# Slot-credit counting for the row-max score banks and the attention output banks: semaphores pre-loaded by the Vector engine, with waits shifted to match

A Trainium2 kernel in raw Bass, reviewed for correctness before it was run.

## The reference

~~~python
import numpy as np
import jax
import jax.numpy as jnp
def _softmax(x, axis=-1):
    return jax.nn.softmax(x, axis=axis)
def _gelu(x):
    return jax.nn.gelu(x, approximate=True)
def _silu(x):
    return jax.nn.silu(x)
def _sigmoid(x):
    return jax.nn.sigmoid(x)
def _layernorm(x, axis=-1, eps=1e-05):
    m = jnp.mean(x, axis=axis, keepdims=True)
    v = jnp.var(x, axis=axis, keepdims=True)
    return (x - m) / jnp.sqrt(v + eps)
def _scatter_add(tgt, idx, src, axis=0):
    return tgt.at[idx].add(src)
def _segment_sum(src, seg, n):
    return jax.ops.segment_sum(src, seg, n)
kernel_name = 'mk_prb_d1_jaxref_r8_b21353'
def setup_inputs(seed: int=0):
    np.random.seed(seed)
    _w = jnp.asarray
    def _L0_attn_setup():
        import jax, jax.numpy as jnp
        import numpy as np
        import math
        N_EMBED = 256
        N_HEAD = 16
        HEAD_DIM = N_EMBED // N_HEAD // 2
        LAYER = 2
        LAMBDA_INIT = 0.8 - 0.6 * math.exp(-0.3 * (LAYER - 1))
        B, T = (2, 256)
        EPS = 1e-05
        def _causal_sdpa(q, k, v):
            Tq = q.shape[2]
            scale = 1.0 / math.sqrt(q.shape[-1])
            scores = jnp.einsum('bhqd,bhkd->bhqk', q, k) * scale
            mask = jnp.tril(jnp.ones((Tq, Tq), dtype=bool))
            scores = jnp.where(mask, scores, -jnp.inf)
            probs = jax.nn.softmax(scores, axis=-1)
            return jnp.einsum('bhqk,bhkv->bhqv', probs, v)
        key = jax.random.key(seed)
        ks = jax.random.split(key, 7)
        s = 1.0 / math.sqrt(N_EMBED)
        return {'x': jax.random.normal(ks[0], (B, T, N_EMBED), dtype=jnp.float32), 'Wqkv': jax.random.normal(ks[1], (N_EMBED, 3 * N_EMBED), dtype=jnp.float32) * s, 'Wproj': jax.random.normal(ks[2], (N_EMBED, N_EMBED), dtype=jnp.float32) * s, 'lambda_q1': jax.random.normal(ks[3], (HEAD_DIM,), dtype=jnp.float32) * 0.1, 'lambda_k1': jax.random.normal(ks[4], (HEAD_DIM,), dtype=jnp.float32) * 0.1, 'lambda_q2': jax.random.normal(ks[5], (HEAD_DIM,), dtype=jnp.float32) * 0.1, 'lambda_k2': jax.random.normal(ks[6], (HEAD_DIM,), dtype=jnp.float32) * 0.1}
    _L0_attn_in = _L0_attn_setup()
    def _L0_ffn_setup():
        import jax, jax.numpy as jnp
        import numpy as np
        BF16 = jnp.bfloat16
        E4M3 = jnp.float8_e4m3fn
        FEATURES = 256
        HIDDEN = 1024
        B, S = (4, 256)
        def _qdot(x, w, out_dtype=BF16):
            return jnp.dot(x.astype(E4M3), w.astype(E4M3), preferred_element_type=out_dtype)
        key = jax.random.key(seed)
        k1, k2, k3 = jax.random.split(key, 3)
        x = jax.random.normal(k1, (B, S, FEATURES), dtype=BF16)
        w_gating = jax.random.normal(k2, (2, FEATURES, HIDDEN), dtype=jnp.float32) / np.sqrt(FEATURES)
        w_linear = jax.random.normal(k3, (HIDDEN, FEATURES), dtype=jnp.float32) / np.sqrt(HIDDEN)
        return {'x': x, 'w_gating': w_gating, 'w_linear': w_linear}
    _L0_ffn_in = _L0_ffn_setup()
    _d = {'L0_attn_x': _L0_attn_in['x'], 'L0_attn_Wqkv': _L0_attn_in['Wqkv'], 'L0_attn_Wproj': _L0_attn_in['Wproj'], 'L0_attn_lambda_q1': _L0_attn_in['lambda_q1'], 'L0_attn_lambda_k1': _L0_attn_in['lambda_k1'], 'L0_attn_lambda_q2': _L0_attn_in['lambda_q2'], 'L0_attn_lambda_k2': _L0_attn_in['lambda_k2'], 'L0_ffn_w_gating': _L0_ffn_in['w_gating'], 'L0_ffn_w_linear': _L0_ffn_in['w_linear']}
    _x0 = _d['L0_attn_x']
    _d['L0_attn_x'] = jax.random.normal(jax.random.fold_in(jax.random.key(seed), 1), (1, 1024, 256), dtype=_x0.dtype)
    del _x0
    return _d
def reference(L0_attn_x, L0_attn_Wqkv, L0_attn_Wproj, L0_attn_lambda_q1, L0_attn_lambda_k1, L0_attn_lambda_q2, L0_attn_lambda_k2, L0_ffn_w_gating, L0_ffn_w_linear):
    def _L0_attn_ref(x, Wqkv, Wproj, lambda_q1, lambda_k1, lambda_q2, lambda_k2):
        import jax, jax.numpy as jnp
        import numpy as np
        import math
        N_EMBED = 256
        N_HEAD = 16
        HEAD_DIM = N_EMBED // N_HEAD // 2
        LAYER = 2
        LAMBDA_INIT = 0.8 - 0.6 * math.exp(-0.3 * (LAYER - 1))
        B, T = (2, 256)
        EPS = 1e-05
        def _causal_sdpa(q, k, v):
            Tq = q.shape[2]
            scale = 1.0 / math.sqrt(q.shape[-1])
            scores = jnp.einsum('bhqd,bhkd->bhqk', q, k) * scale
            mask = jnp.tril(jnp.ones((Tq, Tq), dtype=bool))
            scores = jnp.where(mask, scores, -jnp.inf)
            probs = jax.nn.softmax(scores, axis=-1)
            return jnp.einsum('bhqk,bhkv->bhqv', probs, v)
        Bx, Tx, Cfull = x.shape
        C = Cfull // 2
        qkv = x @ Wqkv
        q1, k1, q2, k2, v = jnp.split(qkv, [C, 2 * C, 3 * C, 4 * C], axis=-1)
        def heads(t, d):
            return t.reshape(Bx, Tx, N_HEAD, d).transpose(0, 2, 1, 3)
        q1, k1, q2, k2 = (heads(t, HEAD_DIM) for t in (q1, k1, q2, k2))
        v = heads(v, 2 * HEAD_DIM)
        lam = jnp.exp(jnp.dot(lambda_q1, lambda_k1)) - jnp.exp(jnp.dot(lambda_q2, lambda_k2)) + LAMBDA_INIT
        A1 = _causal_sdpa(q1, k1, v)
        A2 = _causal_sdpa(q2, k2, v)
        diff = A1 - lam * A2
        rms = jnp.sqrt(jnp.mean(diff * diff, axis=-1, keepdims=True) + EPS)
        diff = diff / rms
        diff = (1.0 - LAMBDA_INIT) * diff
        out = diff.transpose(0, 2, 1, 3).reshape(Bx, Tx, Cfull)
        return out @ Wproj
    def _L0_ffn_ref(x, w_gating, w_linear):
        import jax, jax.numpy as jnp
        import numpy as np
        BF16 = jnp.bfloat16
        E4M3 = jnp.float8_e4m3fn
        FEATURES = 256
        HIDDEN = 1024
        B, S = (4, 256)
        def _qdot(x, w, out_dtype=BF16):
            return jnp.dot(x.astype(E4M3), w.astype(E4M3), preferred_element_type=out_dtype)
        ff_gate = _qdot(x, w_gating[0])
        gate_value = jax.nn.gelu(ff_gate)
        ff1 = _qdot(x, w_gating[1])
        activations = gate_value * ff1
        outputs = _qdot(activations, w_linear)
        return outputs
    x = L0_attn_x
    xn = _layernorm(x, axis=-1)
    x = x + _L0_attn_ref(xn, L0_attn_Wqkv, L0_attn_Wproj, L0_attn_lambda_q1, L0_attn_lambda_k1, L0_attn_lambda_q2, L0_attn_lambda_k2) + _L0_ffn_ref(xn, L0_ffn_w_gating, L0_ffn_w_linear)
    return x
_drawn_inputs = setup_inputs
def setup_inputs(seed=0):
    import zlib
    import numpy as np
    out = dict(_drawn_inputs(seed))
    spreads = {}
    factors = {'L0_attn_lambda_k1': 41.885, 'L0_attn_lambda_q2': 6.881, 'L0_attn_lambda_k2': 4.014}
    for name, (base, spread) in spreads.items():
        noise = np.random.default_rng([zlib.crc32(name.encode()), seed]).standard_normal(out[name].shape)
        drawn = base * np.exp(spread * noise) if base else spread * noise
        out[name] = jnp.asarray(drawn.astype(out[name].dtype))
    for name, factor in factors.items():
        out[name] = (out[name] * factor).astype(out[name].dtype)
    return out
~~~

## The kernel before

This version passed the check below.

~~~python
import math
from contextlib import ExitStack
import concourse.bass as bass
from concourse import mybir
ALU = mybir.AluOpType
ACT = mybir.ActivationFunctionType
AX_X = mybir.AxisListType.X
F32 = mybir.dt.float32
BF16 = mybir.dt.bfloat16
FP8 = mybir.dt.float8e4
P = 128
T = 1024
C = 256
TB = T // P
KC = C // P
HEADS = 16
DK = 8
DV = 16
HG = 4
J = 4
BR = 2
HID = 1024
HC = HID // P
HALF = 512
NPART = 3
ROWS = NPART * NPART * DK
ROWS_M = ROWS + NPART
VW = 32
UNIT = 3 * HALF
LAG = 6
EPS = 1e-5
LAMBDA_INIT = 0.8 - 0.6 * math.exp(-0.3)
SCALE = 1.0 / math.sqrt(DK)
NEG = -3.0e38
PIECES = [
    [(0, 4, 0, 0), (3, 1, 384, 512), (1, 3, 128, 640), (0, 4, 512, 1024)],
    [(1, 4, 512, 0), (2, 4, 512, 512), (3, 4, 512, 1024)],
    [(2, 2, 256, 0), (6, 2, 768, 256), (7, 1, 896, 512), (5, 3, 640, 640), (4, 4, 512, 1024)],
]
DIAGONALS = [[(0, 512, 2), (640, 0, 1)], [], [(0, 256, 3), (640, 384, 2)]]
VALUE_ORDER = [(0, 0), (0, 3), (0, 2), (0, 1), (1, 0), (1, 1), (1, 2),
               (2, 0), (2, 4), (2, 3), (2, 2), (2, 1)]
STEPS = len(VALUE_ORDER)
LAST_OF_HALF = (7, 11)
class Own:
    def __init__(self, eng, sem):
        self.eng, self.sem, self.base, self.n = eng, sem, 0, 0
    def mark(self, ins):
        ins.then_inc(self.sem, 1)
        self.n += 1
    def wait(self):
        self.eng.wait_ge(self.sem, self.base + self.n)
    def step(self, ins):
        self.mark(ins)
        self.wait()
    def enter(self, i, per):
        self.entry, self.per = self.n, per
        self.base, self.n = i * per + self.entry, 0
    def leave(self, times):
        assert self.n == self.per, (self.n, self.per)
        self.base, self.n = 0, self.entry + times * self.per
def diff_attention_ffn_kernel(nc, x, w_qkv, w_proj, lq1, lk1, lq2, lk2, w_gating, w_linear, out):
    x_rows = x[0].rearrange("(b p) c -> p b c", p=P)
    out_rows = out[0].rearrange("(b p) c -> p b c", p=P)
    with ExitStack() as ctx:
        def sb(name, shape, dt):
            return ctx.enter_context(nc.sbuf_tensor(name, shape, dt))
        def sem(name):
            return ctx.enter_context(nc.semaphore(name))
        ps = ctx.enter_context(nc.psum_tensor("ps", [P, 8, HALF], F32))
        probs = sb("probs", [P, STEPS, UNIT], F32)
        arena = probs[:, :, :].rearrange("p s u -> p (s u)")
        taken = [0]
        def early(words):
            at = taken[0]
            taken[0] += words
            assert taken[0] <= STEPS * UNIT
            return arena[:, at:at + words]
        w_gate = early(2 * KC * HID).rearrange("p (g k h) -> p g k h", g=2, k=KC)
        w_lin = early(HC * C).rearrange("p (c n) -> p c n", c=HC)
        w_q = early(KC * 3 * C).rearrange("p (k n) -> p k n", k=KC)
        xn = early(TB * C).rearrange("p (b c) -> p b c", b=TB)
        parts = early(4 * NPART * T // 2).bitcast(BF16).rearrange("p (i a t) -> p i a t", i=4, a=NPART)
        hidden = sb("hidden", [P, HC, T], FP8)
        x_sb = sb("x_sb", [P, TB, C], F32)
        xn_t = sb("xn_t", [P, KC, T], F32)
        x8 = sb("x8", [P, KC, T], FP8)
        w_gate8 = sb("w_gate8", [P, 2, KC, HID], FP8)
        w_lin8 = sb("w_lin8", [P, HC, C], FP8)
        w_p = sb("w_p", [P, 2, C], F32)
        lam_in = sb("lam_in", [P, 4, DK], F32)
        lam_w = sb("lam_w", [P, 16], F32)
        lam_junk = sb("lam_junk", [P, 2, DK], F32)
        neg_lam = sb("neg_lam", [P, 1], F32)
        stats = sb("stats", [P, TB, 6], F32)
        mean_var = sb("mean_var", [P, TB, 2], F32)
        rstd = sb("rstd", [P, 3, TB], F32)
        ident = sb("ident", [P, P], F32)
        rest = sb("rest", [P, 2, HALF], F32)
        gated = sb("gated", [P, 2, HALF], BF16)
        ffn = sb("ffn", [P, 2, 2 * HALF], BF16)
        v_all = sb("v_all", [P, HG, TB, J * VW], F32)
        v_now = sb("v_now", [P, TB, J * VW], F32)
        q_st = sb("q_st", [P, BR, J, T], BF16)
        k_st = sb("k_st", [P, BR, J, T], BF16)
        causal = sb("causal", [P, T], BF16)
        max_junk = sb("max_junk", [P, 2, T], BF16)
        max_now = sb("max_now", [P, BR, TB, J], F32)
        max_all = sb("max_all", [P, TB, HG * BR * J], F32)
        max_rest = early(2 * T)[0:32, :].rearrange("p (a t) -> p a t", a=2)
        max_parts = sb("max_parts", [32, NPART, T], BF16)
        o_t = sb("o_t", [P, BR, 32, VW], F32)
        r_sum = sb("r_sum", [P, BR, 32], F32)
        attn = sb("attn", [P, BR, 32, DV], F32)
        diff_now = sb("diff_now", [P, 32, DV], F32)
        square = sb("square", [P, 32, DV], F32)
        ss_now = sb("ss_now", [P, 32], F32)
        diff = xn_t[:, :, :].rearrange("p k (b d) -> p (k b) d", d=DV).rearrange("p (g b) d -> p g b d", g=HG)
        ss = sb("ss", [P, HG, 32], F32)
        fin = arena[:, 0:2 * T].rearrange("p (b g d) -> p b g d", b=32, g=HG)
        out_t = arena[:, 2 * T:4 * T].rearrange("p (h t) -> p h t", h=2)
        y = arena[:, 4 * T:6 * T].rearrange("p (b c) -> p b c", b=TB)
        q_dram = nc.dram_tensor("q_parts", [BR, HEADS, NPART, DK, T], BF16, kind="Internal").ap()
        k_dram = nc.dram_tensor("k_parts", [BR, HEADS, NPART, NPART, DK, T], BF16, kind="Internal").ap()
        m_dram = nc.dram_tensor("m_parts", [HG * BR * J, NPART, T], BF16, kind="Internal").ap()
        x_in = [sem(f"x_in{b}") for b in range(TB)]
        wq_in, wg_in, wl_in, wp_in, lam_in_s = (sem(n) for n in (
            "wq_in", "wg_in", "wl_in", "wp_in", "lam_in_s"))
        ident_set, causal_set, ones_set, v_cleared, v_ones = (sem(n) for n in (
            "ident_set", "causal_set", "ones_set", "v_cleared", "v_ones"))
        dve_own, pool_own, act_own = sem("dve_own"), sem("pool_own"), sem("act_own")
        pool_went_on, dve_went_on = sem("pool_went_on"), sem("dve_went_on")
        var_ready, root_ready, xn_ready, xt_ready, xt_out, x8_ready = (sem(n) for n in (
            "var_ready", "root_ready", "xn_ready", "xt_ready", "xt_out", "x8_ready"))
        qk_ready, hi_ready, rest_ready, mid_ready, low_ready = (sem(n) for n in (
            "qk_ready", "hi_ready", "rest_ready", "mid_ready", "low_ready"))
        v_ready, v_out = sem("v_ready"), sem("v_out")
        parts_written = [sem("parts_written0"), sem("parts_written1")]
        w8_ready, up_ready, gelu_ready, hidden_ready, down_ready, ffn_out, res_ready = (sem(n) for n in (
            "w8_ready", "up_ready", "gelu_ready", "hidden_ready", "down_ready", "ffn_out", "res_ready"))
        dots_ready, lam_exp, lam_ready = sem("dots_ready"), sem("lam_exp"), sem("lam_ready")
        st_in = [sem("stack0_in"), sem("stack1_in")]
        row_scores, row_taken, max_ready, max_t, m_ready, m_written = (sem(n) for n in (
            "row_scores", "row_taken", "max_ready", "max_t", "m_ready", "m_written"))
        st2_in = [sem("stack0_in2"), sem("stack1_in2")]
        scores_ready, exp_done, masked = sem("scores_ready"), sem("exp_done"), sem("masked")
        o_ready = [sem("o_ready0"), sem("o_ready1")]
        o_taken = [sem("o_taken0"), sem("o_taken1")]
        v_set = [sem("v_set0"), sem("v_set1")]
        ms_ready, rms_ready, out_t_ready, y_ready, y_added, y_out = (sem(n) for n in (
            "ms_ready", "rms_ready", "out_t_ready", "y_ready", "y_added", "y_out"))
        block = ctx.enter_context(nc.Block())
        TENSORS = [("q", 0), ("k", 0), ("q", 1), ("k", 1)]
        FFN_ORDER = ([("up", 0, c) for c in range(HC)] + [("up", 1, 0), ("up", 1, 1), ("up", 1, 2), ("down", 0, 0)]
                     + [("up", 1, c) for c in range(3, HC)] + [("down", 1, 0)])
        def load_stack(sp, hg, br, arrived, with_max):
            heads = bass.ds(hg * J, J)
            for b in range(NPART):
                sp.dma_start(q_st[24 * b:24 * b + 24, br, :, :],
                             q_dram[br, heads].rearrange("h a d t -> (a d) h t")).then_inc(arrived[br], 16)
            sp.dma_start(k_st[0:ROWS, br, :, :],
                         k_dram[br, heads].rearrange("h b a d t -> (b a d) h t")).then_inc(arrived[br], 16)
            if with_max:
                sp.dma_start(q_st[ROWS:ROWS_M, br, :, :],
                             m_dram[bass.ds(hg * (BR * J) + br * J, J)].rearrange("h a t -> a h t")
                             ).then_inc(arrived[br], 16)
        @block.sync
        def _(sp):
            for b in range(TB):
                sp.dma_start(x_sb[:, b, :], x_rows[:, b, :]).then_inc(x_in[b], 16)
            for k in range(KC):
                sp.dma_start(w_q[:, k, :], w_qkv[k * P:(k + 1) * P, :]).then_inc(wq_in, 16)
            sp.dma_start(w_lin, w_linear.rearrange("(c p) n -> p c n", p=P)).then_inc(wl_in, 16)
            for j in range(J):
                for e in range(2):
                    sp.dma_start(w_p[32 * j + 16 * e:32 * j + 16 * e + 16, :, :],
                                 w_proj.rearrange("(p e j d) n -> e j d p n", p=2, e=2, j=J)[e, j]
                                 ).then_inc(wp_in, 16)
            for i, (kind, br) in enumerate(TENSORS):
                sp.wait_ge(low_ready, 4 + i + 1)
                for a in range(NPART):
                    if kind == "q":
                        sp.dma_start(q_dram[br, :, a], parts[:, i, a, :]).then_inc(parts_written[br], 16)
                    else:
                        for r in range(NPART):
                            sp.dma_start(k_dram[br, :, a, r], parts[:, i, a, :]).then_inc(parts_written[br], 16)
            sp.wait_ge(ones_set, 1)
            for br in range(BR):
                sp.wait_ge(parts_written[br], 16 * (NPART + NPART * NPART))
                load_stack(sp, 0, br, st_in, False)
            with sp.Fori(1, HG) as i:
                for br in range(BR):
                    sp.wait_ge(row_scores, i * (BR * J * TB) + (br - 1) * J * TB)
                    load_stack(sp, i, br, st_in, False)
            sp.wait_ge(m_ready, 1)
            sp.dma_start(m_dram, max_parts[:, :, :]).then_inc(m_written, 16)
            sp.wait_ge(m_written, 16)
            sp.wait_ge(row_scores, HG * BR * J * TB)
            for br in range(BR):
                load_stack(sp, 0, br, st2_in, True)
            with sp.Fori(1, HG) as i:
                for br in range(BR):
                    sp.wait_ge(scores_ready, i * (BR * STEPS) + (br - 1) * STEPS)
                    load_stack(sp, i, br, st2_in, True)
            for b in range(4):
                sp.wait_ge(y_added, b + 1)
                sp.dma_start(out_rows[:, 2 * b:2 * b + 2, :], y[:, 2 * b:2 * b + 2, :]).then_inc(y_out, 16)
            sp.wait_ge(y_out, 64)
        @block.gpsimd
        def _(pool):
            own = Own(pool, pool_own)
            own.step(pool.memset(ident[:, :], 0.0))
            pool.affine_select(out=ident[:, :], in_=ident[:, :], pattern=[[-1, P]], compare_op=ALU.not_equal,
                               fill=1.0, base=0, channel_multiplier=1).then_inc(ident_set, 1)
            pool.wait_ge(ident_set, 1)
            pool.memset(k_st[64:96, :, :, :], 1.0).then_inc(ones_set, 1)
            pool.wait_ge(ones_set, 1)
            own.step(pool.memset(v_all[:, :, :, :], 0.0))
            pool.memset(v_all[:, :, :, :].rearrange("p g b (j w) -> p (g b j) w", j=J)[:, :, DV:DV + 1], 1.0
                        ).then_inc(v_ones, 1)
            own.step(pool.memset(causal[:, :], 0.0))
            pool.affine_select(out=causal[:, T - P:T], in_=causal[:, T - P:T], pattern=[[-1, P]],
                               compare_op=ALU.is_ge, fill=NEG, base=0, channel_multiplier=1
                               ).then_inc(causal_set, 1)
            for h in range(2):
                pool.wait_ge(ffn_out, h + 1)
                pool.tensor_tensor(x_sb[:, 4 * h:4 * h + 4, :].rearrange("p b c -> p (b c)"),
                                   x_sb[:, 4 * h:4 * h + 4, :].rearrange("p b c -> p (b c)"),
                                   ffn[:, h, :], ALU.add).then_inc(res_ready, 1)
            with pool.Fori(0, HG * BR) as g:
                for n in range(STEPS):
                    if not DIAGONALS[n // J]:
                        continue
                    pool.wait_ge(exp_done, g * STEPS + n + 1)
                    pool.sem_inc(pool_went_on, 1)
                    for at, stride, count in DIAGONALS[n // J]:
                        blocks, pattern = probs[:, n, at:at + P], [[1, P]]
                        if count > 1:
                            blocks = probs[:, n, at:at + stride * count].rearrange(
                                "p (k s) -> p k s", k=count)[:, :, 0:P]
                            pattern = [[0, count], [1, P]]
                        ins = pool.affine_select(out=blocks, in_=blocks, pattern=pattern, compare_op=ALU.is_ge,
                                                 fill=0.0, base=0, channel_multiplier=-1)
                    ins.then_inc(masked, 1)
        def mid(act, u):
            i, h = u % 4, u // 4
            act.wait_ge(rest_ready, u + 1)
            act.activation(parts[:, i, 1, h * HALF:(h + 1) * HALF], rest[:, u % 2, :], ACT.Copy
                           ).then_inc(mid_ready, 1)
        @block.scalar
        def _(act):
            own = Own(act, act_own)
            for g in range(2):
                for k in range(KC):
                    act.dma_start(w_gate[:, g, k, :], w_gating[g, k * P:(k + 1) * P, :]).then_inc(wg_in, 16)
            for n, v in enumerate((lq1, lk1, lq2, lk2)):
                act.dma_start(lam_in[:, n, :], v.partition_broadcast(P)).then_inc(lam_in_s, 16)
            act.wait_ge(var_ready, 1)
            act.activation(rstd[:, 1, :], rstd[:, 0, :], ACT.Sqrt).then_inc(root_ready, 1)
            for h in range(2):
                act.wait_ge(xt_ready, h + 1)
                act.activation(xn_t[:, :, h * HALF:(h + 1) * HALF], ps[:, 2 * h:2 * h + 2, :], ACT.Copy
                               ).then_inc(xt_out, 1)
            act.wait_ge(wg_in, 64)
            for g in range(2):
                for k in range(KC):
                    act.activation(w_gate8[:, g, k, :], w_gate[:, g, k, :], ACT.Copy, saturate=False
                                   ).then_inc(w8_ready, 1)
            for u in range(8):
                i, h = u % 4, u // 4
                cols = slice(h * HALF, (h + 1) * HALF)
                act.wait_ge(qk_ready, u + 1)
                act.activation(parts[:, i, 0, cols], ps[:, (4 + u) % 8, :], ACT.Copy).then_inc(hi_ready, 1)
                if u > 0:
                    mid(act, u - 1)
            mid(act, 7)
            act.wait_ge(wl_in, 16)
            act.activation(w_lin8[:, :, :], w_lin, ACT.Copy, saturate=False).then_inc(w8_ready, 1)
            act.wait_ge(v_ones, 1)
            for b in range(TB):
                act.wait_ge(v_ready, b // 2 + 1)
                act.activation(v_all[:, :, b, :].rearrange("p g (j w) -> p g j w", j=J)[:, :, :, 0:DV],
                               ps[:, 4 + b // 2, (b % 2) * C:(b % 2 + 1) * C].rearrange(
                                   "p (g j d) -> p g j d", g=HG, j=J), ACT.Copy).then_inc(v_out, 1)
            ups = 0
            for s, (kind, h, c) in enumerate(FFN_ORDER):
                act.wait_ge(up_ready, s + 1)
                bank = 2 * (s % 4)
                if kind == "up":
                    if ups >= 2:
                        act.wait_ge(hidden_ready, ups - 1)
                    act.activation(gated[:, ups % 2, :], ps[:, bank, :], ACT.Gelu_apprx_tanh
                                   ).then_inc(gelu_ready, 1)
                    ups += 1
                else:
                    act.activation(ffn[:, h, :], ps[:, bank:bank + 2, :].rearrange("p b n -> p (b n)"), ACT.Copy
                                   ).then_inc(ffn_out, 1)
            act.wait_ge(dots_ready, 2)
            act.activation(lam_w[:, 2:4], lam_w[:, 0:2], ACT.Exp).then_inc(lam_exp, 1)
            with act.Fori(0, HG * BR) as g:
                for n in range(STEPS):
                    act.wait_ge(scores_ready, g * STEPS + n + 1)
                    act.activation(probs[:, n, :], ps[:, 3 * (n % 2):3 * (n % 2) + 3, :].rearrange(
                        "p b n -> p (b n)"), ACT.Exp, scale=SCALE).then_inc(exp_done, 1)
            act.wait_ge(ms_ready, 1)
            act.activation(ss[:, :, :], ss[:, :, :], ACT.Sqrt).then_inc(rms_ready, 1)
        @block.vector
        def _(dve):
            own = Own(dve, dve_own)
            for b in range(TB):
                dve.wait_ge(x_in[b], 16)
                own.mark(dve.bn_stats(stats[:, b, :], x_sb[:, b, :]))
            own.wait()
            for b in range(TB):
                own.mark(dve.bn_aggr(mean_var[:, b, :], stats[:, b, :]))
            own.wait()
            dve.tensor_scalar(rstd[:, 0, :], mean_var[:, :, 1], EPS, None, ALU.add).then_inc(var_ready, 1)
            dve.wait_ge(root_ready, 1)
            own.step(dve.reciprocal(rstd[:, 2, :], rstd[:, 1, :]))
            for b in range(TB):
                dve.tensor_scalar(xn[:, b, :], x_sb[:, b, :], mean_var[:, b, 0:1], rstd[:, 2, b:b + 1],
                                  ALU.subtract, ALU.mult).then_inc(xn_ready, 1)
            for h in range(2):
                dve.wait_ge(xt_out, h + 1)
                dve.tensor_copy(x8[:, :, h * HALF:(h + 1) * HALF], xn_t[:, :, h * HALF:(h + 1) * HALF],
                                saturate=False).then_inc(x8_ready, 1)
            def low(u):
                i, h = u % 4, u // 4
                dve.wait_ge(mid_ready, u + 1)
                cols = slice(h * HALF, (h + 1) * HALF)
                dve.tensor_tensor(parts[:, i, 2, cols], rest[:, u % 2, :], parts[:, i, 1, cols], ALU.subtract
                                  ).then_inc(low_ready, 1)
            for u in range(8):
                i, h = u % 4, u // 4
                if u >= 2:
                    dve.wait_ge(low_ready, u - 1)
                dve.wait_ge(hi_ready, u + 1)
                dve.tensor_tensor(rest[:, u % 2, :], ps[:, (4 + u) % 8, :],
                                  parts[:, i, 0, h * HALF:(h + 1) * HALF], ALU.subtract).then_inc(rest_ready, 1)
                if u > 0:
                    low(u - 1)
            low(7)
            dve.wait_ge(lam_in_s, 64)
            for n in range(2):
                dve.tensor_tensor_reduce(out=lam_junk[:, n, :], in0=lam_in[:, 2 * n, :], in1=lam_in[:, 2 * n + 1, :],
                                         scale=1.0, scalar=0.0, op0=ALU.mult, op1=ALU.add,
                                         accum_out=lam_w[:, n:n + 1]).then_inc(dots_ready, 1)
            ups = 0
            for s, (kind, h, c) in enumerate(FFN_ORDER):
                if kind == "up":
                    dve.wait_ge(gelu_ready, ups + 1)
                    dve.tensor_tensor(hidden[:, c, h * HALF:(h + 1) * HALF], ps[:, 2 * (s % 4) + 1, :],
                                      gated[:, ups % 2, :], ALU.mult, saturate=False).then_inc(hidden_ready, 1)
                    ups += 1
            dve.wait_ge(lam_exp, 1)
            own.step(dve.tensor_tensor(lam_w[:, 4:5], lam_w[:, 3:4], lam_w[:, 2:3], ALU.subtract))
            own.step(dve.tensor_scalar(neg_lam[:, :], lam_w[:, 4:5], -LAMBDA_INIT, None, ALU.add))
            dve.wait_ge(causal_set, 1)
            with dve.Fori(0, HG) as i:
                for br in range(BR):
                    for j in range(J):
                        for b in range(TB):
                            w = (br * J + j) * TB + b
                            keys = P * (b + 1)
                            dve.wait_ge(row_scores, i * (BR * J * TB) + w + 1)
                            dve.wait_ge(row_taken, i * (BR * J * TB) + max(w - 1, 0))
                            dve.sem_inc(dve_went_on, 1)
                            dve.tensor_tensor_reduce(
                                out=max_junk[:, w % 2, 0:keys],
                                in0=ps[:, 2 * (w % 2):2 * (w % 2) + 2, :].rearrange("p b n -> p (b n)")[:, 0:keys],
                                in1=causal[:, T - keys:T], scale=1.0, scalar=NEG, op0=ALU.add, op1=ALU.max,
                                accum_out=max_now[:, br, b, j:j + 1]).then_inc(row_taken, 1)
                    dve.wait_ge(row_taken, i * (BR * J * TB) + (br + 1) * J * TB)
                    dve.tensor_copy(max_all[:, :, bass.ds(i * (BR * J) + br * J, J)],
                                    max_now[:, br, :, :]).then_inc(max_ready, 1)
            dve.wait_ge(max_t, 1)
            high = ps[0:32, 4:6, :].rearrange("p b n -> p (b n)")
            own.step(dve.tensor_scalar(max_rest[:, 0, :], high, -1.0, None, ALU.mult))
            own.step(dve.tensor_copy(max_parts[:, 0, :], max_rest[:, 0, :]))
            own.step(dve.tensor_tensor(max_rest[:, 1, :], max_rest[:, 0, :], max_parts[:, 0, :], ALU.subtract))
            own.step(dve.tensor_copy(max_parts[:, 1, :], max_rest[:, 1, :]))
            dve.tensor_tensor(max_parts[:, 2, :], max_rest[:, 1, :], max_parts[:, 1, :], ALU.subtract
                              ).then_inc(m_ready, 1)
            dve.wait_ge(v_out, TB)
            for h in range(2):
                dve.tensor_copy(v_now[:, 4 * h:4 * h + 4, :], v_all[:, 0, 4 * h:4 * h + 4, :]).then_inc(v_set[h], 1)
            with dve.Fori(0, HG) as i:
                own.enter(i, 10)
                for br in range(BR):
                    for h in range(2):
                        dve.wait_ge(o_ready[h], i * BR + br + 1)
                        dve.transpose(o_t[:, br, 16 * h:16 * h + 16, :].rearrange("p b w -> p (b w)"),
                                      ps[:, 6 + h, :]).then_inc(o_taken[h], 1)
                        if br == 1:
                            dve.tensor_copy(v_now[:, 4 * h:4 * h + 4, :],
                                            v_all[:, bass.ds((i + 1) % HG, 1), 4 * h:4 * h + 4, :]
                                            ).then_inc(v_set[h], 1)
                    dve.wait_ge(o_taken[1], i * BR + br + 1)
                    own.step(dve.reciprocal(r_sum[:, br, :], o_t[:, br, :, DV]))
                    own.mark(dve.tensor_tensor(attn[:, br, :, :], o_t[:, br, :, 0:DV],
                                               r_sum[:, br, :].unsqueeze(2).broadcast_to([P, 32, DV]), ALU.mult))
                own.wait()
                own.step(dve.tensor_scalar(diff_now[:, :, :], attn[:, 1, :, :], neg_lam[:, 0:1], None, ALU.mult))
                own.step(dve.tensor_tensor(diff_now[:, :, :], diff_now[:, :, :], attn[:, 0, :, :], ALU.add))
                own.mark(dve.tensor_copy(diff[:, bass.ds(i, 1), :, :].rearrange("p g b d -> p (g b) d"),
                                         diff_now[:, :, :]))
                own.step(dve.tensor_tensor(square[:, :, :], diff_now[:, :, :], diff_now[:, :, :], ALU.mult))
                own.step(dve.tensor_reduce(ss_now[:, :], square[:, :, :], AX_X, ALU.add))
                own.step(dve.tensor_copy(ss[:, bass.ds(i, 1), :].rearrange("p g b -> p (g b)"), ss_now[:, :]))
                own.leave(HG)
            own.wait()
            f = 1.0 / (1.0 - LAMBDA_INIT) ** 2
            dve.tensor_scalar(ss[:, :, :], ss[:, :, :], f / DV, EPS * f, ALU.mult, ALU.add).then_inc(ms_ready, 1)
            dve.wait_ge(rms_ready, 1)
            own.step(dve.reciprocal(ss[:, :, :], ss[:, :, :]))
            for g in range(HG):
                own.mark(dve.tensor_tensor(fin[:, :, g, :], diff[:, g, :, :],
                                           ss[:, g, :].unsqueeze(2).broadcast_to([P, 32, DV]), ALU.mult))
            own.wait()
            for p in range(2):
                dve.transpose(out_t[:, p, :], fin[:, :, 2 * p:2 * p + 2, :].rearrange("p b g d -> p b (g d)")
                              ).then_inc(out_t_ready, 1)
            dve.wait_ge(res_ready, 2)
            for b in range(4):
                dve.wait_ge(y_ready, b + 1)
                dve.tensor_tensor(y[:, 2 * b:2 * b + 2, :].rearrange("p b c -> p (b c)"), ps[:, b, :],
                                  x_sb[:, 2 * b:2 * b + 2, :].rearrange("p b c -> p (b c)"), ALU.add
                                  ).then_inc(y_added, 1)
        @block.tensor
        def _(pe):
            pe.wait_ge(ident_set, 1)
            for b in range(TB):
                pe.wait_ge(xn_ready, b + 1)
                for k in range(KC):
                    ins = pe.transpose(ps[:, 2 * (b // 4) + k, (b % 4) * P:(b % 4 + 1) * P],
                                       xn[:, b, k * P:(k + 1) * P], ident[:, :])
                if b % 4 == 3:
                    ins.then_inc(xt_ready, 1)
            pe.wait_ge(wq_in, 32)
            for u in range(8):
                i, h = u % 4, u // 4
                pe.wait_ge(xt_out, h + 1)
                for k in range(KC):
                    ins = pe.matmul(ps[:, (4 + u) % 8, :], w_q[:, k, i * P:(i + 1) * P],
                                    xn_t[:, k, h * HALF:(h + 1) * HALF], start=(k == 0), stop=(k == KC - 1))
                ins.then_inc(qk_ready, 1)
            for b in range(TB):
                pe.wait_ge(rest_ready, b // 2 + 1)
                for k in range(KC):
                    ins = pe.matmul(ps[:, 4 + b // 2, (b % 2) * C:(b % 2 + 1) * C],
                                    xn_t[:, k, b * P:(b + 1) * P], w_q[:, k, 2 * C:3 * C],
                                    start=(k == 0), stop=(k == KC - 1))
                if b % 2 == 1:
                    ins.then_inc(v_ready, 1)
            pe.wait_ge(x8_ready, 2)
            pe.wait_ge(w8_ready, 5)
            pe.wait_ge(rest_ready, 8)
            ups = 0
            released = []
            for s, (kind, h, c) in enumerate(FFN_ORDER):
                if s in (2, 3):
                    pe.wait_ge(v_out, TB)
                if s >= 4:
                    pe.wait_ge(*released[s - 4])
                bank = 2 * (s % 4)
                if kind == "up":
                    for g in range(2):
                        for k in range(KC):
                            ins = pe.matmul(ps[:, bank + g, :], w_gate8[:, g, k, c * P:(c + 1) * P],
                                            x8[:, k, h * HALF:(h + 1) * HALF], start=(k == 0), stop=(k == KC - 1))
                    ups += 1
                    released.append((hidden_ready, ups))
                else:
                    pe.wait_ge(hidden_ready, (h + 1) * HC)
                    for b in range(4):
                        for cc in range(HC):
                            tok = (4 * h + b) * P
                            ins = pe.matmul(ps[:, bank + b // 2, (b % 2) * C:(b % 2 + 1) * C],
                                            hidden[:, cc, tok:tok + P], w_lin8[:, cc, :],
                                            start=(cc == 0), stop=(cc == HC - 1))
                    released.append((ffn_out, h + 1))
                ins.then_inc(up_ready, 1)
            for s in range(len(FFN_ORDER) - 4, len(FFN_ORDER)):
                pe.wait_ge(*released[s])
            with pe.Fori(0, HG) as i:
                for br in range(BR):
                    pe.wait_ge(st_in[br], i * 64 + 64)
                    for j in range(J):
                        for b in range(TB):
                            w = (br * J + j) * TB + b
                            pe.wait_ge(row_taken, i * (BR * J * TB) + max(w - 1, 0))
                            for h in range(b // 4 + 1):
                                n = min(HALF, P * (b + 1) - h * HALF)
                                ins = pe.matmul(ps[:, 2 * (w % 2) + h, 0:n], q_st[0:ROWS, br, j, b * P:(b + 1) * P],
                                                k_st[0:ROWS, br, j, h * HALF:h * HALF + n], start=True, stop=True)
                            ins.then_inc(row_scores, 1)
            pe.wait_ge(max_ready, HG * BR)
            for b in range(TB):
                ins = pe.transpose(ps[0:32, 4 + b // 4, (b % 4) * P:(b % 4 + 1) * P], max_all[:, b, :], ident[:, :])
            ins.then_inc(max_t, 1)
            pe.wait_ge(m_ready, 1)
            def scores(i, n):
                br, u, j = n // STEPS, n % STEPS // J, n % J
                if n % STEPS == 0:
                    pe.wait_ge(st2_in[br], i * 80 + 80)
                if not (isinstance(i, int) and i == 0 and n < 2):
                    pe.wait_ge(exp_done, i * (BR * STEPS) + n - 1)
                for kb, wide, q0, at in PIECES[u]:
                    bank = 3 * (n % 2) + at // HALF
                    ins = pe.matmul(ps[:, bank, at % HALF:at % HALF + wide * P],
                                    k_st[0:ROWS_M, br, j, kb * P:(kb + 1) * P],
                                    q_st[0:ROWS_M, br, j, q0:q0 + wide * P], start=True, stop=True)
                ins.then_inc(scores_ready, 1)
            def values(i, n):
                br, m = n // STEPS, n % STEPS
                u, which = VALUE_ORDER[m]
                kb, wide, q0, at = PIECES[u][which]
                half = q0 // HALF
                if u == 1:
                    pe.wait_ge(exp_done, i * (BR * STEPS) + br * STEPS + 2 * J)
                else:
                    pe.wait_ge(masked, i * (BR * 2 * J) + br * 2 * J + (J if u == 0 else 2 * J))
                if m < 2:
                    pe.wait_ge(o_taken[m], i * BR + br)
                if br == 0 and m in (0, 8):
                    pe.wait_ge(v_set[m // 8], i + 1)
                for j in range(J):
                    ins = pe.matmul(ps[32 * j:32 * j + 32, 6 + half, q0 % HALF:q0 % HALF + wide * P],
                                    v_now[:, kb, 32 * j:32 * j + 32], probs[:, u * J + j, at:at + wide * P],
                                    start=(m < 2), stop=(m in LAST_OF_HALF), skip_group_check=True)
                if m in LAST_OF_HALF:
                    ins.then_inc(o_ready[LAST_OF_HALF.index(m)], 1)
            for n in range(LAG):
                scores(0, n)
            with pe.Fori(0, HG - 1) as i:
                for n in range(BR * STEPS):
                    if n + LAG < BR * STEPS:
                        scores(i, n + LAG)
                    else:
                        scores(i + 1, n + LAG - BR * STEPS)
                    values(i, n)
            for n in range(BR * STEPS):
                if n + LAG < BR * STEPS:
                    scores(HG - 1, n + LAG)
                values(HG - 1, n)
            pe.wait_ge(wp_in, 16 * 8)
            pe.wait_ge(out_t_ready, 2)
            for b in range(TB):
                for p in range(2):
                    ins = pe.matmul(ps[:, b // 2, (b % 2) * C:(b % 2 + 1) * C], out_t[:, p, b * P:(b + 1) * P],
                                    w_p[:, p, :], start=(p == 0), stop=(p == 1))
                if b % 2 == 1:
                    ins.then_inc(y_ready, 1)
_INS = ["L0_attn_x", "L0_attn_Wqkv", "L0_attn_Wproj", "L0_attn_lambda_q1", "L0_attn_lambda_k1",
        "L0_attn_lambda_q2", "L0_attn_lambda_k2", "L0_ffn_w_gating", "L0_ffn_w_linear"]
def kernel(**inputs):
    import numpy as np
    import concourse.bacc as bacc
    from concourse.bass_utils import run_bass_kernel_spmd
    nc = bacc.Bacc("TRN2", target_bir_lowering=False, num_devices=1)
    arrays, args = {}, []
    for name in _INS:
        a = np.ascontiguousarray(inputs[name])
        arrays[name] = a
        args.append(nc.dram_tensor(name, a.shape, mybir.dt.from_np(a.dtype), kind="ExternalInput").ap())
    out = nc.dram_tensor("out", (1, T, C), F32, kind="ExternalOutput").ap()
    diff_attention_ffn_kernel(nc, *args, out)
    got = run_bass_kernel_spmd(nc, [arrays], core_ids=[0])
    return got.results[0]["out"]
~~~

## The change

The two "buffer free" semaphores, `row_taken` and `o_taken`, now start with credits for the slots that are empty at the outset: two for the double-buffered row-score banks, one for each attention output bank. Every wait then uses one uniform formula, such as `i * (BR * J * TB) + w + 1`, in place of `max(w - 1, 0)` and waits for zero. The first score row of a later head group may also start once its own bank pair is free, without waiting for the row in the other pair.

~~~diff
--- before.py
+++ after.py
@@ -355,23 +355,24 @@
             dve.wait_ge(lam_exp, 1)
             own.step(dve.tensor_tensor(lam_w[:, 4:5], lam_w[:, 3:4], lam_w[:, 2:3], ALU.subtract))
             own.step(dve.tensor_scalar(neg_lam[:, :], lam_w[:, 4:5], -LAMBDA_INIT, None, ALU.add))
             dve.wait_ge(causal_set, 1)
+            dve.sem_inc(row_taken, 2)
             with dve.Fori(0, HG) as i:
                 for br in range(BR):
                     for j in range(J):
                         for b in range(TB):
                             w = (br * J + j) * TB + b
                             keys = P * (b + 1)
                             dve.wait_ge(row_scores, i * (BR * J * TB) + w + 1)
-                            dve.wait_ge(row_taken, i * (BR * J * TB) + max(w - 1, 0))
+                            dve.wait_ge(row_taken, i * (BR * J * TB) + w + 1)
                             dve.sem_inc(dve_went_on, 1)
                             dve.tensor_tensor_reduce(
                                 out=max_junk[:, w % 2, 0:keys],
                                 in0=ps[:, 2 * (w % 2):2 * (w % 2) + 2, :].rearrange("p b n -> p (b n)")[:, 0:keys],
                                 in1=causal[:, T - keys:T], scale=1.0, scalar=NEG, op0=ALU.add, op1=ALU.max,
                                 accum_out=max_now[:, br, b, j:j + 1]).then_inc(row_taken, 1)
-                    dve.wait_ge(row_taken, i * (BR * J * TB) + (br + 1) * J * TB)
+                    dve.wait_ge(row_taken, i * (BR * J * TB) + (br + 1) * J * TB + 2)
                     dve.tensor_copy(max_all[:, :, bass.ds(i * (BR * J) + br * J, J)],
                                     max_now[:, br, :, :]).then_inc(max_ready, 1)
             dve.wait_ge(max_t, 1)
             high = ps[0:32, 4:6, :].rearrange("p b n -> p (b n)")
@@ -383,8 +384,10 @@
                               ).then_inc(m_ready, 1)
             dve.wait_ge(v_out, TB)
             for h in range(2):
                 dve.tensor_copy(v_now[:, 4 * h:4 * h + 4, :], v_all[:, 0, 4 * h:4 * h + 4, :]).then_inc(v_set[h], 1)
+            for h in range(2):
+                dve.sem_inc(o_taken[h], 1)
             with dve.Fori(0, HG) as i:
                 own.enter(i, 10)
                 for br in range(BR):
                     for h in range(2):
@@ -394,9 +397,9 @@
                         if br == 1:
                             dve.tensor_copy(v_now[:, 4 * h:4 * h + 4, :],
                                             v_all[:, bass.ds((i + 1) % HG, 1), 4 * h:4 * h + 4, :]
                                             ).then_inc(v_set[h], 1)
-                    dve.wait_ge(o_taken[1], i * BR + br + 1)
+                    dve.wait_ge(o_taken[1], i * BR + br + 2)
                     own.step(dve.reciprocal(r_sum[:, br, :], o_t[:, br, :, DV]))
                     own.mark(dve.tensor_tensor(attn[:, br, :, :], o_t[:, br, :, 0:DV],
                                                r_sum[:, br, :].unsqueeze(2).broadcast_to([P, 32, DV]), ALU.mult))
                 own.wait()
@@ -487,9 +490,9 @@
                     pe.wait_ge(st_in[br], i * 64 + 64)
                     for j in range(J):
                         for b in range(TB):
                             w = (br * J + j) * TB + b
-                            pe.wait_ge(row_taken, i * (BR * J * TB) + max(w - 1, 0))
+                            pe.wait_ge(row_taken, i * (BR * J * TB) + w + 1)
                             for h in range(b // 4 + 1):
                                 n = min(HALF, P * (b + 1) - h * HALF)
                                 ins = pe.matmul(ps[:, 2 * (w % 2) + h, 0:n], q_st[0:ROWS, br, j, b * P:(b + 1) * P],
                                                 k_st[0:ROWS, br, j, h * HALF:h * HALF + n], start=True, stop=True)
@@ -520,9 +523,9 @@
                     pe.wait_ge(exp_done, i * (BR * STEPS) + br * STEPS + 2 * J)
                 else:
                     pe.wait_ge(masked, i * (BR * 2 * J) + br * 2 * J + (J if u == 0 else 2 * J))
                 if m < 2:
-                    pe.wait_ge(o_taken[m], i * BR + br)
+                    pe.wait_ge(o_taken[m], i * BR + br + 1)
                 if br == 0 and m in (0, 8):
                     pe.wait_ge(v_set[m // 8], i + 1)
                 for j in range(J):
                     ins = pe.matmul(ps[32 * j:32 * j + 32, 6 + half, q0 % HALF:q0 % HALF + wide * P],
~~~

## The check

The check is the build for the chip, then a run in the instruction-level simulator with its race detector on. The run must end, and the outputs must be finite and agree with the reference within bounds. The ways it can end:

A. it passes
B. a data race: two accesses to the same memory (SBUF, PSUM or DRAM) that nothing orders, a PSUM bank conflict among them
C. a semaphore race: a wait that different increments can meet, or an increment or clear that is not ordered with a wait and can change what the wait sees
D. deadlock or hang: instructions wait on each other for ever, whether the build finds the cycle, the simulator stops, or the run times out
E. NaN or inf turns up in an output or on the way
F. wrong values: finite, but they differ from the reference by more than the check allows
G. a read of memory that was never written or still holds another tile's data, or an access out of bounds
H. the build refuses the kernel: no space, an operand or instruction that the hardware rules do not allow, or a check of the builder such as low-precision accumulation
I. the chip stops the program with an error

## The review, before the run

**`row_taken`, counts.** One trip has BR·J·TB = 64 rows. After `dve.sem_inc(row_taken, 2)`, R finished reductions leave the value at R + 2. The Tensor engine's wait for `i*64 + w + 1` therefore means R ≥ i*64 + w − 1, so row w−2, the last user of bank pair `2 * (w % 2)`, is finished.
- i=0, w=0 and w=1 wait for 1 and 2, and the credit alone meets both.
- i=0, w=2 waits for 3, which is the first reduction.
- i=1, w=0 waits for 65, so R ≥ 63. Row 62, which read banks 0–1, is done, while row 63 may still be reading banks 2–3.
- i=1, w=1 waits for 66, so R ≥ 64 and row 63 is done.

The wait at w=0 is the only one weaker than before. Row 0 writes `ps[:, 0, 0:128]`, so it meets neither the address nor the bank of row 63.

**`row_taken` on the Vector engine.** The same value guards `max_junk[:, w % 2, ...]` against row w−2. The wait before the copy to `max_all` became `... + (br + 1) * J * TB + 2`. At i=0, br=0 that is 34, which is 32 reductions plus 2. At i=3, br=1 it is 258, the final total. `st2_in` already reaches 320, so the size of the count is not new. The copy still sees all of `max_now`. Its source is rewritten only in the next trip, behind that trip's `row_taken` waits, as before.

**Ordering of the credit.** A sequencer increment and completion increments now share a semaphore, which deserves the least trust. Nothing else increments `row_taken`, and the Vector engine itself waits for 1 before the first reduction. Only the credit can meet that wait, so credit and first reduction are ordered. Each later increment comes from one in-order engine. No reader relies on the credit to prove that earlier Vector work is complete. FFN banks are still released to the Tensor engine by `pe.wait_ge(*released[s])`.

**`o_taken`.** Each half gets one credit. The Tensor engine waits for `i * BR + br + 1`: 1 for the first use, 2 after one transpose, 8 for the eighth and last use. At m=0 and m=1 `VALUE_ORDER` gives halves 0 and 1, so the index matches banks 6 and 7. The Vector engine's wait on `o_taken[1]` became `i * BR + br + 2`, the credit plus the transposes so far, so `o_t` is complete before `reciprocal`. Credit and first transpose are ordered through the Tensor engine: credit, value matmuls, `o_ready[h]`, transpose. `v_now` is still ordered by `v_set`, because the credit may pass before those copies finish.

**Missed users.** `row_taken` and `o_taken` appear only in the Vector and Tensor programs, and every wait on them was shifted. SP reloads stacks on `row_scores` and `scores_ready`, which are unchanged.

**Deadlock.** The Tensor engine now cannot start row 0 before the Vector engine passes `lam_exp` and `causal_set`. `lam_exp` needs the FFN and `dots_ready`; `causal_set` needs only GpSimd set-up. Neither needs a score row. The `o_taken` credits come after `m_ready` and `v_out`. The Tensor engine reaches `values(0, 0)` after `m_ready`, and its earlier `scores` calls need only the stack load counted by `st2_in[0]` and Exp results. There is no cycle.

**Build.** `sem_inc` is already used on the Vector and GpSimd engines; an amount of 2 is new. The Trainium skill's main guide lists compute semaphores as stepping by 1, so a refusal is conceivable. This is a standalone sequencer increment, however, not a completion update of a compute instruction.

**Data.** No shape, dtype, address or arithmetic changes, so values, NaN and unwritten reads stay as in the version that passed. The `[P, TB, HG * BR * J]` maxima and the `start` flags are untouched.

Chances: A 88%, B 2%, C 5%, D 2%, E 0.5%, F 0.5%, G 0.5%, H 1%, I 0.5%.

Forecast: A

## The result

The version passed the check.

## Which parts matter

Each of these was run through the same check:

- the change without its part at lines 366 to 366 (from `dve.wait_ge(row_taken, i * (BR * J * TB) + max(w - 1, 0))`) of the kernel before: passed the check
- the change without its part at lines 373 to 373 (from `dve.wait_ge(row_taken, i * (BR * J * TB) + (br + 1) * J * TB)`) of the kernel before: failed with a data race ("RaceCondition: Single-core race (core 0) / READ(max_now) without proper synchronization with prior op WRITE(max_now) which is DVE instruction #127, but this READ is only synchronized with DVE instructions through #126. / Prior Instruction I-803 : DVE TENSOR_TENSOR_REDUCE_ADD_MAX out=[dt.bfloat16@max_junk_set:[[2048, 128], [1, 896]], dt.float32@max_now_set+27:[[64, 128], [1, 1]]] in=[dt.float32@ps_set:[[4096, 128], [1, 896]], dt.bfloat16@causal_set+128:[[1024, 128], [1, 896]], -300000000000000000000000000000000000000, 1] isa_opcode=174 verify=True op_name")
- the change without its part at lines 491 to 524 (from `pe.wait_ge(row_taken, i * (BR * J * TB) + max(w - 1, 0))`) of the kernel before: failed with a data race ("PsumBankConflict: PSUM bank conflict (core 0): DVE READ(ps) and the earlier PE WRITE(ps) both use PSUM bank 0, partitions 0-31, and nothing orders them: the earlier instruction is PE instruction #179 and engine DVE is only synchronized with PE instructions through #177. Two engines may not access one 2048-byte PSUM bank within the same 32-partition quadrant at the same time, reads included and whether or not their bytes overlap (here partitions 0-127 on PE and 0-127 on DVE): the bank is one single-ported RAM per partition and the hardware does not arbitr")

## Why

The credit moves the zero point of two counters, so a wait on them has to move with it to keep its meaning. After `dve.sem_inc(row_taken, 2)`, the value is finished reductions plus two.

**Tensor engine, row banks.** Trip i holds 64 rows. The wait `i * (BR * J * TB) + w + 1` means at least 64i + w − 1 reductions are done, so row w−2, the last user of banks `2 * (w % 2)` and the next one, has been read.

The run with the old Tensor waits shows the slip. Row 2 then waits for 1, which the credit meets while row 0 may still be in the bank. Before row 0 the Tensor program issues 16 transposes, 16 query/key matmuls, 16 value matmuls, 64 `up` matmuls and 64 `down` matmuls, 176 in all. Rows 0, 1 and 2 take one matmul each, so #177 is row 0 and #179 is row 2. The tool reports a DVE read of bank 0 "only synchronized with PE instructions through #177" against a write by #179. That is row 0's read against row 2's write.

**Vector engine, copy to `max_all`.** The wait ends in `+ (br + 1) * J * TB + 2`. Without the `+ 2`, the first copy waits for 32, which 30 reductions plus the credit meet. Rows 30 and 31 are then unordered.

The failing run names `max_now_set+27`. In `[P, BR, TB, J]` that is br=0, b=6, j=3, which is row 30, and its width of 896 matches `P * (b + 1)`. The Vector program has 64 compute instructions before the credit. If each `sem_inc` counts as an instruction, the credit is #65 and row r's reduction is #67 + 2r, so #127 is row 30 of the first trip. Engine order alone did not cover this read; the tool wanted the semaphore.

**Vector engine, wait before each reduction.** Leaving this wait at `max(w - 1, 0)` passed. It then asks for two fewer reductions than before the change. The order comes through the Tensor engine instead: the reduction waits for its `row_scores`, and that row's matmuls waited until row w−2 was reduced. This orders both the reuse of `max_junk[:, w % 2, ...]` and the credit against the first reduction.

**Output banks.** `o_taken[h]` is one credit plus the transposes done. The Tensor engine waits for `i * BR + br + 1`, so all earlier transposes of that bank are done. The Vector engine waits for `i * BR + br + 2` before `reciprocal` reads `o_t`.
- With the Tensor wait left one lower, the second use would be admitted by the credit, and matmuls could overwrite a bank still being transposed (not run alone).
- With the Vector wait left one lower, `reciprocal` could read `o_t` before the transpose of its second half completes (not run).

**Start-up.** Row 0 needs the credit, which follows `lam_exp` and `causal_set`; neither depends on a score row. With the waits shifted and the credit missing, the Tensor engine would wait for the first count and the Vector engine for row 0's scores, for ever (not run).

**What is not settled.** The part at lines 491 to 524 holds both Tensor waits, `row_taken` and `o_taken`. Its run failed on the row banks first, so the `o_taken` arithmetic rests on reading the code and on the full version's pass.

## On a chip

The pass leaves open how the chip behaves with a sequencer increment of 2 on a semaphore that compute instructions also raise; the Trainium skill's main guide lists compute steps of 1, and nothing shown runs this on a chip. The code uses the credit as a count of empty slots, and the skill's PSUM page warns that a sequencer increment does not signal that earlier engine work is complete, so the code must not rely on it for that.

## The review in hindsight

The review was right. What decided it was turning each wait into finished work, "R ≥ i*64 + w − 1", and then checking the first trips and the trip boundary with numbers. It also checked that the copy's wait became 32 reductions plus 2, which the run without that part showed to be necessary.

One reason was sound but leaned on a wait that turned out to be redundant. The review argued "the Vector engine itself waits for 1 before the first reduction", and said that the same value guards `max_junk`. The run with that wait left at the old formula passed. The wait is sufficient, but the chain through the Tensor engine's `row_taken` wait and `row_scores` already gives the order. The review used such a chain for `o_taken` ("credit, value matmuls, `o_ready[h]`, transpose") and could have used it here. That would also have supported a chance below 5% for C.

## What to carry to other kernels

When a semaphore gains initial credits, list every wait on it and restate each as "this much work has finished"; a wait left at its old number is met early by the credit. Include waits by the engine that raises the semaphore itself: the copy from `max_now` raced with its own engine's reductions when its wait was not shifted. For each wait, also ask whether a chain through another engine already gives the order, because that helps to show which shifts are essential and which may be redundant as long as the waits in that chain are themselves shifted.
